# A change to a kernel

A Trainium2 kernel in raw Bass. Each change is traced through the code before it is run; then its result is given, and at the end why.

## The inputs

From the reference program:

~~~python
kernel_name = 'mk_dlrm_tower_d1_rec_r8_6b3d88'
~~~

The reference program's inputs, by name, type and shape:

~~~text
r_dense_features: float32 [512, 128]
ids: int32 [512, 26]
tbl_0: float32 [125000, 128]
tbl_1: float32 [1000, 128]
tbl_2: float32 [12500, 128]
tbl_3: float32 [1250, 128]
tbl_4: float32 [1250, 128]
tbl_5: float32 [1000, 128]
tbl_6: float32 [1000, 128]
tbl_7: float32 [1000, 128]
tbl_8: float32 [1250, 128]
tbl_9: float32 [1250, 128]
tbl_10: float32 [1250, 128]
tbl_11: float32 [1000, 128]
tbl_12: float32 [1000, 128]
tbl_13: float32 [12500, 128]
tbl_14: float32 [1000, 128]
tbl_15: float32 [1000, 128]
tbl_16: float32 [1250, 128]
tbl_17: float32 [1250, 128]
tbl_18: float32 [12500, 128]
tbl_19: float32 [12500, 128]
tbl_20: float32 [12500, 128]
tbl_21: float32 [12500, 128]
tbl_22: float32 [1000, 128]
tbl_23: float32 [1000, 128]
tbl_24: float32 [1000, 128]
tbl_25: float32 [1000, 128]
W_top1: float32 [479, 512]
b_top1: float32 [512]
W_top2: float32 [512, 256]
b_top2: float32 [256]
W_top3: float32 [256, 1]
~~~

## The kernel

This version passes the check below. Parts that the changes do not touch are left out, as marked.

~~~python
import concourse.bass as bass
from concourse import mybir
from contextlib import ExitStack
N_TABLES = 26
CHUNKS = 8
SELECTED = 12
def dlrm_tower_kernel(nc, ids, ids_rows, dense, sel_tables, tables, second, w1, w2, b2, w3, out):
    f32, f32r, i32 = mybir.dt.float32, mybir.dt.float32r, mybir.dt.int32
    ACT, ALU = mybir.ActivationFunctionType, mybir.AluOpType
    P = 128
    T = ids.shape[1]
    S = len(sel_tables)
    F = S + 1 + len(tables)
    M = len(tables)
    RP = sel_tables[0].shape[0] // CHUNKS
    R = F // 2
    Q = 4
    SLOT = 32
    SB = P // Q
    U = 4
    HB = SB // U
    NS = R + 1
    NK = -(-NS // Q)
    NG = -(-M // Q)
    H1, H2 = w1.shape[2], w2.shape[2]
    C1 = H1 // P
    HH, CH = H1 // 2, C1 // 2
    BP = T * P
    TB = 4
    BY_DMA = 3
    IB = 3
    HT = 4
    RB = 2
    GB = 3
    WS = 2
    WARM = 6
    WV = -(-(NK + 1) // WS)
    LEAD = RP - RP % 16
    table_parts = [slice(0, LEAD), slice(LEAD, RP)]
    HALF = CHUNKS * P // 2
    steps = [tuple(range(i, min(i + 2, S))) for i in range(0, S, 2)]
    NSTEP = len(steps)
    def step_of(i):
        return [n for n in range(NSTEP) if i in steps[n]][0]
    def group(q):
        return range(Q * q, min(Q * q + Q, M))
    def moved(t):
        return (t, "moved", None)
    groups = [(t, q) for t in (0, 1) for q in range(NG)]
    AFTER = [max(0, min(n - 1, NG)) for n in range(NSTEP + 1)]
    turns = groups + [moved(0)]
    for t in range(1, T - 1):
        turns += [(t + 1, 0), (t + 1, 1), (t - 1, None), (t + 1, 2), moved(t)] + [(t + 1, q) for q in range(3, NG)]
    turns += [(T - 2, None), moved(T - 1), (T - 1, 0, None), (T - 1, 1, None)]
    HN = BP // 2
    LAST = NSTEP - 1
    def turns_after(n):
        return turns[AFTER[n]:AFTER[n + 1]]
    BESIDE = turns.index(moved(0))
    bank_of = [4 + n % 2 if n < BESIDE else 3 + (n - BESIDE) % 3 for n in range(len(turns))]
    def user_before(n):
        return max([m for m in range(n) if bank_of[m] == bank_of[n]], default=None)
    def by_act(n):
        return n < AFTER[-1] or (turns[n][-1] is not None and turns[n][1] < 2)
    def act_turns(n):
        return len([m for m in range(n) if by_act(m)])
    def dve_turns(n):
        return n - act_turns(n)
    def loads(i):
        return sum(len(table_parts) if n < S else 1 for n in range(i % TB, i + 1, TB))
    def piece(i):
        return slice(WS * (i - S - 1), min(WS * (i - S), NK + 1))
    def by_dve(n, c):
        return (CHUNKS - 1) * n + c + 1
    def used(n, c):
        return CHUNKS * n + c + 1
    with ExitStack() as ctx:
        def sb(name, shape, dt=f32):
            return ctx.enter_context(nc.sbuf_tensor(name, shape, dt))
        def sem(name):
            return ctx.enter_context(nc.semaphore(name))
        ids_sb = sb("ids_sb", [P, T, M], i32)
        ids_short_rows = nc.dram_tensor("ids_short_rows", [S, BP], mybir.dt.int16).ap()
        ident = sb("ident", [P, P])
        ident_r = sb("ident_r", [S, S], f32r)
        rows = sb("rows", [P, RB, M, P])
# ... lines 87 to 102 left out
        picked = [sb(f"picked{i}", [P, NK, Q, SB]) for i in range(2)]
        sampled = [ids_bc[i][:, 0, :].rearrange("p (k n) -> p k n", k=NK) for i in range(2)]
        pairs_hi = [sb(f"pairs_hi{i}", [P, NK, P], f32r) for i in range(2)]
        ids_f = pairs_hi[0][0:S].rearrange("p k n -> p (k n)")
        pairs_lo = [sb(f"pairs_lo{i}", [P, NK, P], f32r) for i in range(2)]
        w1_room = onehots[:].rearrange("p c e n -> p (c e n)")
        def w1_piece(v, part):
            w = H1 * len(range(NK + 1)[piece(S + 1 + v)])
            return w1_room[:, 2 * WS * H1 * v + w * part:2 * WS * H1 * v + w * (part + 1)]
        def w1_at(part, k, cols=slice(0, H1)):
            return w1_piece(k // WS, part).rearrange("p (k n) -> p k n", n=H1)[:, k % WS, cols]
        w2_hi = sb("w2_hi", [P, C1, H2], f32r)
# ... lines 115 to 131 left out
        banks = ctx.enter_context(nc.psum_tensor("banks", [P, 8, H1], f32))
        l1_ps, l2_ps = banks[:, 6, :], banks[:, 7, :]
        l2_last = banks[:, 1, :]
        def bank(n, k):
            return banks[:, 2 * (n % 2) + k, :]
        def tr_ps(n):
            return banks[:, bank_of[n], :].rearrange("p (c n) -> p c n", n=P)
        def gram_ps(u):
            n = u % 2 if u < U else (u - U) % GB
            return banks[:, n, 0:HB * SLOT].rearrange("p (i g) -> p i g", g=SLOT)
        def user_of_gram_bank_before(u):
            return u - 2 if u < U + 2 else None if u == U + 2 else u - GB
        def l1_half(e):
            return l1_ps[:, 0:HH] if e == 0 else banks[:, 0, 0:HH]
        def tab_part(i, part):
            return (tab_lo if part else tab_hi)[i % HT][0:RP, :, :]
        def onehot(n, c):
            return onehots[0:RP, c, 0:len(steps[n]), :]
        def ids_of(n):
            return (ids_bc[n % 2] if n < BY_DMA else ids_bc_h[n % IB])[:, 0:len(steps[n]), :]
        def landed(n):
            return 16 * sum(len(steps[m]) for m in range(n, BY_DMA - 1, -IB))
# ... lines 154 to 182 left out
        zeroed = sem("zeroed")
        ident_ready = sem("ident_ready")
        pads_ready = sem("pads_ready")
        transposed = sem("transposed")
        turn_by_act = sem("turn_by_act")
        turn_by_dve = sem("turn_by_dve")
        dense_copied = sem("dense_copied")
        dense_hi_ready = sem("dense_hi_ready")
        dense_lo_ready = sem("dense_lo_ready")
        bias_hi_ready = sem("bias_hi_ready")
        bias_ready = sem("bias_ready")
        lower_ready = sem("lower_ready")
        ones_ready = sem("ones_ready")
        gram_done = sem("gram_done")
        second_ready = sem("second_ready")
        picked_by_act = sem("picked_by_act")
        picked_by_dve = sem("picked_by_dve")
        sampled_ready = sem("sampled_ready")
        pairs_hi_ready = sem("pairs_hi_ready")
        pairs_lo_ready = sem("pairs_lo_ready")
        layer1_done = sem("layer1_done")
        h1_ready = sem("h1_ready")
        layer2_done = sem("layer2_done")
        h1T_hi_ready = sem("h1T_hi_ready")
        sums_biased = sem("sums_biased")
        y_ready = sem("y_ready")
        y_turned = sem("y_turned")
        y_rows_ready = sem("y_rows_ready")
        stored = sem("stored")
        def turn_views(t, q):
            w = len(group(q))
            src = tr_ps(turns.index((t, q)))[:, 0:w, :].rearrange("p f n -> p n f")
            dst = feats[:, t, :, :, S + 1 + Q * q:S + 1 + Q * q + w].rearrange("p i s f -> p (i s) f")
            return src, dst
        def picked_views(t, h, which):
            src = gram_ps(U * t + h)[:, :, R * which:R * which + NS].rearrange("p i g -> p g i")
            dst = picked[t % 2][:, :, :, HB * h:HB * (h + 1)]
            return src, dst.rearrange("p k j i -> p (k j) i")[:, 0:NS, :]
        def moved_view(t):
            return tr_ps(turns.index(moved(t)))
        block = ctx.enter_context(nc.Block())
        @block.sync
        def _(sp):
            sp.dma_start(ids_i, ids_rows).then_inc(ids_rows_loaded, 16)
            for i in range(S + WV + 1):
                if i >= TB:
                    sp.wait_ge(lo_ready, i - TB + 1)
                if i < S:
                    src = sel_tables[i].rearrange("(p c) d -> p (c d)", c=CHUNKS)
                    if i == 0:
                        part = table_parts[0]
                        sp.dma_start(stage[0][part, 0:HALF], src[part, 0:HALF]).then_inc(half_loaded, 16)
                        sp.dma_start(stage[0][part, HALF:], src[part, HALF:]).then_inc(stage_loaded[0], 16)
                    else:
                        for part in table_parts:
                            sp.dma_start(stage[i % TB][part, :], src[part, :]).then_inc(stage_loaded[i % TB], 16)
                else:
                    src = w2 if i == S else w1[:, piece(i), :]
                    src = src.rearrange("p c n -> p (c n)")
                    sp.dma_start(stage[i % TB][:, 0:src.shape[1]], src).then_inc(stage_loaded[i % TB], 16)
                if i == 1:
                    sp.wait_ge(ids_short, 1)
# ... lines 245 to 257 left out
        def _(pool):
            nc.gpsimd.memset(ident[:], 0.0).then_inc(zeroed, 1)
            pool.wait_ge(zeroed, 1)
            nc.gpsimd.affine_select(out=ident[:], in_=ident[:], compare_op=ALU.not_equal, fill=1.0, base=0,
# ... lines 262 to 265 left out
            for t in range(T):
                for m in range(M):
                    if t >= RB and m % Q == 0:
                        pool.wait_ge(transposed, turns.index((t - RB, m // Q)) + 1)
                    nc.gpsimd.indirect_dma_start(
                        out=rows[:, t % RB, m, :], out_offset=None, in_=tables[m],
# ... lines 272 to 274 left out
        def _(pe):
            def warm_up(count):
                for _ in range(count):
                    nc.tensor.transpose(banks[:, 4, 0:P], ident[:], ident[:])
            def spread_ids(n):
                if n == 0:
                    pe.wait_ge(ids_float, 1)
                    pe.wait_ge(ident_r_ready, 1)
                else:
                    pe.wait_ge(ids_copied, n)
                if n == 1:
                    pe.wait_ge(second_ids_copied, 1)
                for k, i in enumerate(steps[n]):
                    last = nc.tensor.matmul(banks[:, 6 + k, :], ident_r[:, i:i + 1].to_broadcast([S, P]), ids_f,
                                            start=True, stop=True)
                last.then_inc(ids_spread, 1)
            def select_first():
                for k, part in ((0, 0), (0, 1), (1, 0), (1, 1)):
# ... lines 293 to 300 left out
                    for c in range(CHUNKS):
# ... lines 302 to 309 left out
                        if (k, part) == (1, 1):
                            last.then_inc(onehot_used, 1)
            def select_step(n):
                pe.wait_ge(hi_ready, steps[n][-1] + 1)
# ... lines 314 to 316 left out
                for c in range(CHUNKS):
# ... lines 318 to 321 left out
                    for k, i in enumerate(steps[n]):
                        for part in (0, 1):
                            last = nc.tensor.matmul(bank(n, k), tab_part(i, part)[:, c, :], onehots[0:RP, c, k, :],
                                                    start=(c == 0 and part == 0),
                                                    stop=(c == CHUNKS - 1 and part == 1))
                    last.then_inc(onehot_used, 1)
            def select_half(e, chunks=slice(0, CHUNKS)):
                n, cols = LAST, slice(HN * e, HN * (e + 1))
                if e == 0:
# ... lines 331 to 333 left out
                for c in range(CHUNKS)[chunks]:
# ... lines 335 to 340 left out
                    for k, i in enumerate(steps[n]):
                        for part in (0, 1):
                            last = nc.tensor.matmul(bank(n, k)[:, cols], tab_part(i, part)[:, c, :],
                                                    onehots[0:RP, c, k, cols], start=(c == 0 and part == 0),
                                                    stop=(c == CHUNKS - 1 and part == 1))
                    last.then_inc(onehot_used if e == 0 else second_used, 1)
            def free_turn(n):
                before = user_before(n)
                if before is None:
                    if bank_of[n] == 3:
                        pe.wait_ge(selected_copied, NSTEP + 1)
                elif by_act(before):
                    pe.wait_ge(turn_by_act, act_turns(before + 1))
                else:
                    pe.wait_ge(turn_by_dve, dve_turns(before + 1))
            def transpose_group(t, q):
                n = turns.index((t, q))
                pe.wait_ge(gathered[t][q], 16 * len(group(q)))
                free_turn(n)
                for c, m in enumerate(group(q)):
                    last = nc.tensor.transpose(tr_ps(n)[:, c, :], rows[:, t % RB, m, :], ident[:])
                last.then_inc(transposed, 1)
            def gram(t, h):
                u = U * t + h
# ... lines 365 to 367 left out
                if h == 0:
                    turned = [turns.index((t, q)) for q in range(NG)]
                    pe.wait_ge(turn_by_act, max(act_turns(n + 1) for n in turned if by_act(n)))
                    if t >= 1:
                        pe.wait_ge(turn_by_dve, max(dve_turns(n + 1) for n in turned if not by_act(n)))
                before = user_of_gram_bank_before(u)
                if before is None:
                    pe.wait_ge(selected_copied, NSTEP + 1)
                elif before >= 0:
                    pe.wait_ge(picked_by_dve, before + 1)
                for i in range(HB):
                    for s in range(Q):
                        x = feats[:, t, HB * h + i, s, 0:F]
                        last = nc.tensor.matmul(gram_ps(u)[SLOT * s:SLOT * s + F, i, 0:F], x, x, start=True, stop=True)
                last.then_inc(gram_done, 1)
            def move_picked(t):
                n = turns.index(moved(t))
                pe.wait_ge(sampled_ready, t + 1)
                free_turn(n)
                for k in range(NK):
                    last = nc.tensor.transpose(tr_ps(n)[:, k, :], sampled[t % 2][:, k, :], ident[:])
                last.then_inc(transposed, 1)
            def dense_products(t, acc, cols):
                nc.tensor.matmul(acc, dense_hi[:, t, :], w1_at(0, 0, cols), start=True, stop=False)
                nc.tensor.matmul(acc, dense_hi[:, t, :], w1_at(1, 0, cols), start=False, stop=False)
                nc.tensor.matmul(acc, dense_lo[:, t, :], w1_at(0, 0, cols), start=False, stop=False)
            def layer1_dense(t):
                if t == 0:
                    pe.wait_ge(ids_copied, BY_DMA)
                    pe.wait_ge(dense_lo_ready, 1)
                    pe.wait_ge(lo_ready, S + 2)
                else:
                    pe.wait_ge(h1_ready, t)
                dense_products(t, l1_ps, slice(0, H1))
            def layer1_hi(t, ks):
                pe.wait_ge(pairs_hi_ready, t + 1)
                for k in ks:
                    if t == 0:
                        pe.wait_ge(lo_ready, S + k // WS + 2)
                    x = pairs_hi[t % 2][:, k - 1, :]
                    nc.tensor.matmul(l1_ps, x, w1_at(0, k), start=False, stop=False)
                    nc.tensor.matmul(l1_ps, x, w1_at(1, k), start=False, stop=False)
            def layer1_lo(t):
                pe.wait_ge(turn_by_dve, dve_turns(turns.index(moved(t)) + 1))
                for k in range(1, NK + 1):
                    last = nc.tensor.matmul(l1_ps, pairs_lo[t % 2][:, k - 1, :], w1_at(0, k), start=False,
                                            stop=(k == NK))
                last.then_inc(layer1_done, 1)
            def transpose_hidden(t):
                n = turns.index((t, None))
                pe.wait_ge(h1_ready, t + 1)
                free_turn(n)
                for c in range(C1):
                    last = nc.tensor.transpose(tr_ps(n)[:, c, :], h1[t % 2][:, P * c:P * (c + 1)], ident[:])
                last.then_inc(transposed, 1)
            def layer2_start(t, acc):
                if t == 0:
                    pe.wait_ge(ids_copied, BY_DMA)
                    pe.wait_ge(lo_ready, S + 1)
                elif t < T - 1:
                    pe.wait_ge(sums_biased, t)
                else:
                    pe.wait_ge(bias_ready, 1)
                    pe.wait_ge(ones_ready, 1)
                    pe.wait_ge(picked_by_dve, U * t + 3)
                    nc.tensor.matmul(acc, ones[:], b2_rows[:], start=True, stop=False)
            def layer2_hi(t, acc, pieces=range(C1)):
                pe.wait_ge(h1T_hi_ready, t + (1 if pieces[0] == 0 else 2))
                for c in pieces:
                    nc.tensor.matmul(acc, h1T_hi[t % 2][:, c, :], w2_hi[:, c, :], start=(t < T - 1 and c == 0),
                                     stop=False)
                    nc.tensor.matmul(acc, h1T_hi[t % 2][:, c, :], w2_lo[:, c, :], start=False, stop=False)
            def layer2_lo(t, acc, pieces=range(C1)):
                n = turns.index((t, None) if t < T - 1 else (t, 0 if pieces[0] == 0 else 1, None))
                pe.wait_ge(turn_by_dve, dve_turns(n + 1))
                for c in pieces:
                    last = nc.tensor.matmul(acc, h1T_lo[t % 2][:, c, :], w2_hi[:, c, :], start=False,
                                            stop=(c == C1 - 1))
                if pieces[-1] == C1 - 1:
                    last.then_inc(layer2_done, 1)
            def layer2(t):
                layer2_start(t, l2_ps[:, 0:H2])
                layer2_hi(t, l2_ps[:, 0:H2])
                layer2_lo(t, l2_ps[:, 0:H2])
            def last_layer1_dense():
                pe.wait_ge(h1_ready, T - 1)
                dense_products(T - 1, l1_half(0), slice(0, HH))
                pe.wait_ge(picked_by_dve, U * (T - 1) + 2)
                dense_products(T - 1, l1_half(1), slice(HH, H1))
            def last_layer1_hi(e):
                pe.wait_ge(pairs_hi_ready, T)
                cols = slice(HH * e, HH * (e + 1))
                for k in range(1, NK + 1):
                    x = pairs_hi[(T - 1) % 2][:, k - 1, :]
                    nc.tensor.matmul(l1_half(e), x, w1_at(0, k, cols), start=False, stop=False)
                    nc.tensor.matmul(l1_half(e), x, w1_at(1, k, cols), start=False, stop=False)
            def last_layer1_lo(e):
                pe.wait_ge(turn_by_dve, dve_turns(turns.index(moved(T - 1)) + 1))
                cols = slice(HH * e, HH * (e + 1))
                for k in range(1, NK + 1):
                    last = nc.tensor.matmul(l1_half(e), pairs_lo[(T - 1) % 2][:, k - 1, :], w1_at(0, k, cols),
                                            start=False, stop=(k == NK))
                last.then_inc(layer1_done, 1)
            def last_transpose_hidden(e):
                n = turns.index((T - 1, e, None))
                pe.wait_ge(h1_ready, T + e)
                free_turn(n)
                for c in range(CH):
                    at = HH * e + P * c
                    last = nc.tensor.transpose(tr_ps(n)[:, c, :], h1[(T - 1) % 2][:, at:at + P], ident[:])
                last.then_inc(transposed, 1)
            pe.wait_ge(ident_ready, 1)
            warm_up(WARM)
            spread_ids(0)
            warm_up(WARM)
            for n in range(NSTEP):
# ... lines 484 to 494 left out
            transpose_group(1, 1)
            select_half(1, slice(0, 2))
            gram(0, 0)
            select_half(1, slice(2, 4))
            gram(0, 1)
            select_half(1, slice(4, 5))
            transpose_group(1, 2)
            gram(0, 2)
            select_half(1, slice(5, 6))
            transpose_group(1, 3)
            gram(0, 3)
            select_half(1, slice(6, CHUNKS))
            layer1_dense(0)
            for t in range(1, T):
                if t == 1:
                    move_picked(0)
                gram(t, 0)
                if t == 1:
                    transpose_group(2, 0)
                layer1_hi(t - 1, range(1, 3))
                gram(t, 1)
                layer1_hi(t - 1, range(3, NK + 1))
                gram(t, 2)
                layer1_lo(t - 1)
                gram(t, 3)
                if t == T - 1:
                    break
                if t >= 2:
                    transpose_group(t + 1, 0)
                transpose_group(t + 1, 1)
                transpose_hidden(t - 1)
                transpose_group(t + 1, 2)
                move_picked(t)
                layer1_dense(t)
                layer2_start(t - 1, l2_ps[:, 0:H2])
                layer2_hi(t - 1, l2_ps[:, 0:H2])
                for q in range(3, NG):
                    transpose_group(t + 1, q)
                layer2_lo(t - 1, l2_ps[:, 0:H2])
            transpose_hidden(T - 2)
            last_layer1_dense()
            layer2_start(T - 2, l2_ps[:, 0:H2])
            move_picked(T - 1)
            layer2_hi(T - 2, l2_ps[:, 0:H2])
            last_layer1_hi(0)
            last_layer1_lo(0)
            last_layer1_hi(1)
            last_transpose_hidden(0)
            last_layer1_lo(1)
            layer2_lo(T - 2, l2_ps[:, 0:H2])
            last_transpose_hidden(1)
            layer2_start(T - 1, l2_last[:, 0:H2])
            layer2_hi(T - 1, l2_last[:, 0:H2], range(0, CH))
            layer2_lo(T - 1, l2_last[:, 0:H2], range(0, CH))
            layer2_hi(T - 1, l2_last[:, 0:H2], range(CH, C1))
            layer2_lo(T - 1, l2_last[:, 0:H2], range(CH, C1))
            pe.wait_ge(y_ready, T)
            nc.tensor.matmul(l1_ps[0:T, 0:P], y[:], ident[:], start=True, stop=True).then_inc(y_turned, 1)
        @block.scalar
        def _(act):
            def copy_ids(n):
                act.wait_ge(ids_spread, n + 1)
                if n >= 2:
                    act.wait_ge(onehot_by_dve, by_dve(n - 2, CHUNKS - 2))
                    act.wait_ge(onehot_by_act, n - 1)
                w = 1 if n == 0 else len(steps[n])
                nc.scalar.activation(ids_of(n)[:, 0:w, :], banks[:, 6:6 + w, :], ACT.Copy).then_inc(ids_copied, 1)
            def load_ids(n):
                act.wait_ge(ids_kept, 16)
                if n >= BY_DMA + IB:
                    act.wait_ge(onehot_by_dve, by_dve(n - IB, CHUNKS - 2))
                    act.wait_ge(distance_ready, n - IB + 1)
                for k, i in enumerate(steps[n]):
                    act.dma_start(ids_bc_h[n % IB][:, k, :], ids_short_rows[i, :].partition_broadcast(P)).then_inc(
                        ids_landed[n % IB], 16)
            def make_hi(i):
                act.wait_ge(stage_loaded[i % TB], 16 * loads(i))
                if i == S:
                    nc.scalar.activation(w2_hi[:].rearrange("p c n -> p (c n)"), stage[i % TB][:],
                                         ACT.Copy).then_inc(hi_ready, 1)
                    return
                if i >= S:
                    act.wait_ge(second_used, min(WS * (i - S), NK + 1))
                    dst = w1_piece(i - S - 1, 0)
                    nc.scalar.activation(dst, stage[i % TB][:, 0:dst.shape[1]], ACT.Copy).then_inc(hi_ready, 1)
                    return
                if i >= HT:
                    act.wait_ge(onehot_used, used(step_of(i - HT), CHUNKS - 1))
                src = stage[i % TB][0:RP, :].rearrange("p (c d) -> p c d", d=P)
                first = CHUNKS // 2 if i == 0 else 0
                nc.scalar.activation(tab_part(i, 0)[:, first:, :], src[:, first:, :], ACT.Copy).then_inc(hi_ready, 1)
            def make_first_half_hi():
                act.wait_ge(half_loaded, 16 * len(table_parts))
                src = stage[0][0:RP, :].rearrange("p (c d) -> p c d", d=P)
                nc.scalar.activation(tab_part(0, 0)[:, 0:CHUNKS // 2, :], src[:, 0:CHUNKS // 2, :],
                                     ACT.Copy).then_inc(half_hi_ready, 1)
            def make_first_last_onehot(k):
                if k == 0:
                    act.wait_ge(row_numbers, 2)
                    act.wait_ge(ids_copied, 1)
                else:
                    act.wait_ge(second_ids_copied, 1)
                nc.scalar.activation(distance[0:RP, k, :], ids_bc[0][0:RP, k, :], ACT.Abs, scale=-1.0,
                                     bias=row_of[:, CHUNKS - 1:CHUNKS]).then_inc(
                    first_distance if k == 0 else distance_ready, 1)
                act.wait_ge(first_distance if k == 0 else distance_ready, 1)
                nc.scalar.activation(onehots[0:RP, CHUNKS - 1, k, :], distance[0:RP, k, :], ACT.Relu, scale=-1.0,
                                     bias=1.0).then_inc(first_by_act if k == 0 else onehot_by_act, 1)
            def make_distance(n):
                act.wait_ge(onehot_by_act, n)
                if n == 1:
                    act.wait_ge(first_by_act, 1)
                if n < BY_DMA:
                    act.wait_ge(ids_copied, n + 1)
                else:
                    act.wait_ge(ids_landed[n % IB], landed(n))
                nc.scalar.activation(distance[0:RP, 0:len(steps[n]), :], ids_of(n)[0:RP], ACT.Abs, scale=-1.0,
                                     bias=row_of[:, CHUNKS - 1:CHUNKS]).then_inc(distance_ready, 1)
            def make_last_onehot(n):
                act.wait_ge(distance_ready, n + 1)
                act.wait_ge(onehot_used, used(n - 1, CHUNKS - 1))
                nc.scalar.activation(onehot(n, CHUNKS - 1), distance[0:RP, 0:len(steps[n]), :], ACT.Relu, scale=-1.0,
                                     bias=1.0).then_inc(onehot_by_act, 1)
            def copy_selected(n, e=None):
                if e is None or e == 0:
                    act.wait_ge(onehot_used, used(n, CHUNKS - 1))
                else:
                    act.wait_ge(second_used, CHUNKS)
                w, first = len(steps[n]), steps[n][0]
                cols = slice(0, BP) if e is None else slice(HN * e, HN * (e + 1))
                src = banks[:, 2 * (n % 2):2 * (n % 2) + w, cols].rearrange("p f n -> p n f")
                dst = feats[:, :, :, :, first:first + w].rearrange("p t i s f -> p (t i s) f")[:, cols, :]
                nc.scalar.activation(dst, src, ACT.Copy).then_inc(selected_copied, 1)
            def hidden_hi(t, e=None):
                n = turns.index((t, None) if e is None else (t, e, None))
                pieces = slice(0, C1) if e is None else slice(CH * e, CH * (e + 1))
                act.wait_ge(transposed, n + 1)
                if t >= 2:
                    act.wait_ge(layer2_done, t - 1)
                dst = h1T_hi[t % 2][:, pieces, :]
                nc.scalar.activation(dst, tr_ps(n)[:, 0:dst.shape[1], :], ACT.Copy).then_inc(h1T_hi_ready, 1)
            def copy_turn(t, q):
                n = turns.index((t, q))
                if not by_act(n):
                    return
                act.wait_ge(transposed, n + 1)
                src, dst = turn_views(t, q)
                nc.scalar.activation(dst, src, ACT.Copy).then_inc(turn_by_act, 1)
            def copy_picked(t, h):
                act.wait_ge(gram_done, U * t + h + 1)
                if t >= 2:
                    act.wait_ge(sampled_ready, t - 1)
                src, dst = picked_views(t, h, 0)
                nc.scalar.activation(dst, src, ACT.Copy).then_inc(picked_by_act, 1)
            def split_hi(t):
                act.wait_ge(transposed, turns.index(moved(t)) + 1)
                if t >= 2:
                    act.wait_ge(layer1_done, t - 1)
                nc.scalar.activation(pairs_hi[t % 2][:], moved_view(t), ACT.Copy).then_inc(pairs_hi_ready, 1)
            def copy_dense():
                act.wait_ge(dense_loaded, 16)
                nc.scalar.activation(feats[:, :, :, :, S].rearrange("p t i s -> p (t i s)"),
                                     dense_sb[:].rearrange("p t n -> p (t n)"), ACT.Copy).then_inc(dense_copied, 1)
                nc.scalar.activation(dense_hi[:].rearrange("d t (s i) -> d t s i", s=Q),
                                     dense_sb[:].rearrange("d t (i s) -> d t s i", s=Q), ACT.Copy).then_inc(
                    dense_hi_ready, 1)
            def prepare_bias():
                act.wait_ge(small_loaded, 48)
                nc.scalar.activation(b2_hi[:], b2_sb[:], ACT.Copy).then_inc(bias_hi_ready, 1)
                nc.scalar.activation(ones[:], ident[0:2, :], ACT.Relu, scale=0.0, bias=1.0).then_inc(ones_ready, 1)
            def relu1(t):
                act.wait_ge(layer1_done, t + 1)
                if t >= 2:
                    act.wait_ge(transposed, turns.index((t - 2, None)) + 1)
                nc.scalar.activation(h1[t % 2], l1_ps, ACT.Relu).then_inc(h1_ready, 1)
            def last_relu1(e):
                act.wait_ge(layer1_done, T + e)
                if e == 0:
                    act.wait_ge(transposed, turns.index((T - 3, None)) + 1)
                nc.scalar.activation(h1[(T - 1) % 2][:, HH * e:HH * (e + 1)], l1_half(e), ACT.Relu).then_inc(
                    h1_ready, 1)
# ... lines 676 to 717 left out
            make_hi(S + 2)
            split_hi(0)
            copy_turn(2, 0)
            make_hi(S + WV)
            prepare_bias()
            for t in range(1, T):
                copy_picked(t, 0)
                copy_picked(t, 1)
                copy_picked(t, 2)
                relu1(t - 1)
                copy_picked(t, 3)
                if t == T - 1:
                    break
                if t >= 2:
                    copy_turn(t + 1, 0)
                copy_turn(t + 1, 1)
                hidden_hi(t - 1)
                split_hi(t)
            hidden_hi(T - 2)
            split_hi(T - 1)
            last_relu1(0)
            hidden_hi(T - 1, 0)
            last_relu1(1)
            hidden_hi(T - 1, 1)
        @block.vector
        def _(dve):
            def make_lo(i):
                dve.wait_ge(hi_ready, i + 1)
                if i == S:
                    nc.vector.tensor_tensor(w2_lo[:].rearrange("p c n -> p (c n)"), stage[i % TB][:],
                                            w2_hi[:].rearrange("p c n -> p (c n)").bitcast(f32),
                                            ALU.subtract).then_inc(lo_ready, 1)
                    return
                if i >= S:
                    hi, lo = w1_piece(i - S - 1, 0), w1_piece(i - S - 1, 1)
                    nc.vector.tensor_tensor(lo, stage[i % TB][:, 0:hi.shape[1]], hi.bitcast(f32),
                                            ALU.subtract).then_inc(lo_ready, 1)
                    return
                if i >= HT:
                    dve.wait_ge(onehot_used, used(step_of(i - HT), CHUNKS - 1))
                src = stage[i % TB][0:RP, :].rearrange("p (c d) -> p c d", d=P)
                nc.vector.tensor_tensor(tab_part(i, 1), src, tab_part(i, 0).bitcast(f32), ALU.subtract).then_inc(
                    lo_ready, 1)
            def make_onehots(n):
                if n < BY_DMA:
                    dve.wait_ge(ids_copied, n + 1)
                else:
                    dve.wait_ge(ids_landed[n % IB], landed(n))
                for c in range(CHUNKS - 1):
                    dve.wait_ge(onehot_used, used(n - 1, c))
                    nc.vector.tensor_scalar(onehot(n, c), ids_of(n)[0:RP], row_of[:, c:c + 1], None,
                                            ALU.is_equal).then_inc(onehot_by_dve, 1)
            def make_first_onehots(k):
                if k == 0:
                    dve.wait_ge(row_numbers, 2)
                    dve.wait_ge(ids_copied, 1)
                else:
                    dve.wait_ge(second_ids_copied, 1)
                for c in range(CHUNKS - 1):
                    nc.vector.tensor_scalar(onehots[0:RP, c, k, :], ids_bc[0][0:RP, k, :], row_of[:, c:c + 1], None,
                                            ALU.is_equal).then_inc(first_by_dve if k == 0 else onehot_by_dve, 1)
            def copy_turn(t, q):
                n = turns.index((t, q))
                if by_act(n):
                    return
                dve.wait_ge(transposed, n + 1)
                src, dst = turn_views(t, q)
                nc.vector.tensor_copy(dst, src).then_inc(turn_by_dve, 1)
            def copy_picked(t, h):
                if t + h == 0:
                    dve.wait_ge(second_ready, 1)
                dve.wait_ge(picked_by_act, U * t + h + 1)
                src, dst = picked_views(t, h, 1)
                at = second_of[:].rearrange("p k j -> p (k j)")[:, 0:NS]
                nc.vector.copy_predicated(dst, at.unsqueeze(2).to_broadcast(list(src.shape)), src).then_inc(
                    picked_by_dve, 1)
            def order_by_sample(t):
                if t == 0:
                    dve.wait_ge(pads_ready, 1)
                    dve.wait_ge(onehot_used, used(BY_DMA - 1, CHUNKS - 1))
                if t >= 2:
                    dve.wait_ge(transposed, turns.index(moved(t - 2)) + 1)
                dve.wait_ge(picked_by_dve, U * (t + 1))
                nc.vector.transpose(sampled[t % 2].rearrange("p k n -> p (k n)"),
                                    picked[t % 2][:].rearrange("p k j i -> p (k j i)")).then_inc(sampled_ready, 1)
            def split_lo(t):
                dve.wait_ge(pairs_hi_ready, t + 1)
                if t >= 2:
                    dve.wait_ge(layer1_done, t - 1)
                nc.vector.tensor_tensor(pairs_lo[t % 2][:], moved_view(t), pairs_hi[t % 2][:].bitcast(f32),
                                        ALU.subtract).then_inc(turn_by_dve, 1)
            def hidden_lo(t, e=None):
                n = turns.index((t, None) if e is None else (t, e, None))
                pieces = slice(0, C1) if e is None else slice(CH * e, CH * (e + 1))
                dve.wait_ge(h1T_hi_ready, t + 1 + (e or 0))
                if t >= 2:
                    dve.wait_ge(layer2_done, t - 1)
                dst, hi = h1T_lo[t % 2][:, pieces, :], h1T_hi[t % 2][:, pieces, :]
                nc.vector.tensor_tensor(dst, tr_ps(n)[:, 0:dst.shape[1], :], hi.bitcast(f32),
                                        ALU.subtract).then_inc(turn_by_dve, 1)
            def finish(t):
                if t == 0:
                    dve.wait_ge(small_loaded, 48)
                else:
                    dve.wait_ge(y_ready, t)
                dve.wait_ge(layer2_done, t + 1)
                acc = l2_last[:, 0:H2]
                if t < T - 1:
                    nc.vector.tensor_tensor(biased, l2_ps[:, 0:H2], b2_bc, ALU.add).then_inc(sums_biased, 1)
                    dve.wait_ge(sums_biased, t + 1)
                    acc = biased
                nc.vector.scalar_tensor_tensor(h2w3, acc, 0.0, w3_bc[:], ALU.max, ALU.mult,
                                               accum_out=y[:, t:t + 1]).then_inc(y_ready, 1)
            dve.wait_ge(row_numbers, 1)
            nc.vector.tensor_copy(row_of[:], row_of_i[:]).then_inc(row_numbers, 1)
            dve.wait_ge(ident_ready, 1)
            nc.vector.tensor_copy(ident_r[:], ident[0:S, 0:S]).then_inc(ident_r_ready, 1)
            nc.vector.tensor_scalar(minus_lower[:], ident[0:2, 1:2], -1.0, None, ALU.mult).then_inc(lower_ready, 1)
            dve.wait_ge(ids_rows_loaded, 16)
            nc.vector.tensor_copy(ids_f, ids_i).then_inc(ids_float, 1)
            nc.vector.tensor_copy(ids_h, ids_i).then_inc(ids_short, 1)
            dve.wait_ge(ids_spread, 1)
            nc.vector.tensor_copy(ids_bc[0][:, 1, :], banks[:, 7, :]).then_inc(second_ids_copied, 1)
            make_first_onehots(0)
            make_lo(0)
# ... lines 843 to 851 left out
            for i in range(2):
                last = nc.vector.memset(picked[i][:, NK - 1, 2:Q, :], 1.0)
            last.then_inc(pads_ready, 1)
            dve.wait_ge(second_loaded, 16)
            nc.vector.tensor_copy(second_of[:], second_sb[:].rearrange("p j k -> p k j")).then_inc(second_ready, 1)
            dve.wait_ge(dense_hi_ready, 1)
            nc.vector.tensor_tensor(dense_lo[:].rearrange("d t (s i) -> d t s i", s=Q),
                                    dense_sb[:].rearrange("d t (i s) -> d t s i", s=Q),
                                    dense_hi[:].bitcast(f32).rearrange("d t (s i) -> d t s i", s=Q),
                                    ALU.subtract).then_inc(dense_lo_ready, 1)
            make_lo(S)
            copy_picked(0, 0)
# ... lines 864 to 866 left out
            copy_picked(0, 2)
            copy_turn(1, 3)
            copy_picked(0, 3)
            order_by_sample(0)
            make_lo(S + 2)
            split_lo(0)
            make_lo(S + WV)
            dve.wait_ge(bias_hi_ready, 1)
            dve.wait_ge(lower_ready, 1)
            nc.vector.scalar_tensor_tensor(b2_rows[:], b2_hi[:].bitcast(f32), minus_lower[:, 0:1], b2_sb[:], ALU.mult,
                                           ALU.add).then_inc(bias_ready, 1)
            for t in range(1, T):
                copy_picked(t, 0)
                if t >= 2:
                    finish(t - 2)
                copy_picked(t, 1)
                copy_picked(t, 2)
                copy_picked(t, 3)
                order_by_sample(t)
                if t == T - 1:
                    break
                hidden_lo(t - 1)
                copy_turn(t + 1, 2)
                split_lo(t)
                copy_turn(t + 1, 3)
            hidden_lo(T - 2)
            split_lo(T - 1)
            hidden_lo(T - 1, 0)
            finish(T - 2)
            hidden_lo(T - 1, 1)
            finish(T - 1)
            dve.wait_ge(y_turned, 1)
            nc.vector.tensor_copy(y_rows.rearrange("t (i s) -> t s i", s=Q),
                                  l1_ps[0:T, 0:P].rearrange("t (s i) -> t s i", s=Q)).then_inc(y_rows_ready, 1)
def kernel(**inputs):
    import numpy as np
    import concourse.bacc as bacc
    from concourse import mybir
    from concourse.bass_utils import run_bass_kernel_spmd as run
    P, F, Q = 128, N_TABLES + 1, 4
    nc = bacc.Bacc("TRN2", target_bir_lowering=False, num_devices=1)
    arrays = {}
    def give(name, a):
        a = np.ascontiguousarray(a)
        arrays[f"in_{name}"] = a
        return nc.dram_tensor(f"in_{name}", a.shape, mybir.dt.from_np(a.dtype), kind="ExternalInput").ap()
    ids = np.asarray(inputs["ids"])
    B = ids.shape[0]
# ... lines 915 to 924 left out
    R = F // 2
    NK = -(-(R + 1) // Q)
    w1 = np.zeros((P, NK + 1, W1.shape[1]), W1.dtype)
    second = np.zeros((Q, 32, Q, NK), np.int32)
    row = {pair: n for n, pair in enumerate((f, g) for f in range(F) for g in range(f + 1, F))}
# ... lines 930 to 946 left out
    out = nc.dram_tensor("out_0", (B, 1), mybir.dt.float32, kind="ExternalOutput").ap()
# ... lines 948 to 952 left out
~~~

## The check

Each version is built for the chip and then run in the instruction-level simulator with its race detector on. The run must end, and the outputs must be finite and agree with the reference within bounds. A version can fail by a data race, a semaphore race, a deadlock, NaN or inf, wrong values, a read of memory that it has not written, or a refusal by the build. The simulator fills memory that was never written with NaN and refuses most reads of bytes that still belong to an earlier tile.

## Change 1, to the kernel above

~~~diff
--- before.py
+++ after.py
@@ -46,12 +46,14 @@
         return range(Q * q, min(Q * q + Q, M))
     def moved(t):
         return (t, "moved", None)
+    REST = (T - 1, "rest", None)
+    HK = NK // 2
     groups = [(t, q) for t in (0, 1) for q in range(NG)]
     AFTER = [max(0, min(n - 1, NG)) for n in range(NSTEP + 1)]
     turns = groups + [moved(0)]
     for t in range(1, T - 1):
         turns += [(t + 1, 0), (t + 1, 1), (t - 1, None), (t + 1, 2), moved(t)] + [(t + 1, q) for q in range(3, NG)]
-    turns += [(T - 2, None), moved(T - 1), (T - 1, 0, None), (T - 1, 1, None)]
+    turns += [(T - 2, None), moved(T - 1), REST, (T - 1, 0, None), (T - 1, 1, None)]
     HN = BP // 2
     LAST = NSTEP - 1
     def turns_after(n):
@@ -198,6 +200,8 @@
         picked_by_act = sem("picked_by_act")
         picked_by_dve = sem("picked_by_dve")
         sampled_ready = sem("sampled_ready")
+        half_sampled = sem("half_sampled")
+        half_pairs_hi_ready = sem("half_pairs_hi_ready")
         pairs_hi_ready = sem("pairs_hi_ready")
         pairs_lo_ready = sem("pairs_lo_ready")
         layer1_done = sem("layer1_done")
@@ -387,6 +391,16 @@
                 for k in range(NK):
                     last = nc.tensor.transpose(tr_ps(n)[:, k, :], sampled[t % 2][:, k, :], ident[:])
                 last.then_inc(transposed, 1)
+            def move_last(half):
+                n = turns.index(REST if half else moved(T - 1))
+                if half == 0:
+                    pe.wait_ge(half_sampled, 1)
+                else:
+                    pe.wait_ge(sampled_ready, T)
+                free_turn(n)
+                for k in range(HK):
+                    last = nc.tensor.transpose(tr_ps(n)[:, k, :], sampled[(T - 1) % 2][:, HK * half + k, :], ident[:])
+                last.then_inc(transposed, 1)
             def dense_products(t, acc, cols):
                 nc.tensor.matmul(acc, dense_hi[:, t, :], w1_at(0, 0, cols), start=True, stop=False)
                 nc.tensor.matmul(acc, dense_hi[:, t, :], w1_at(1, 0, cols), start=False, stop=False)
@@ -432,7 +446,7 @@
                     pe.wait_ge(picked_by_dve, U * t + 3)
                     nc.tensor.matmul(acc, ones[:], b2_rows[:], start=True, stop=False)
             def layer2_hi(t, acc, pieces=range(C1)):
-                pe.wait_ge(h1T_hi_ready, t + (1 if pieces[0] == 0 else 2))
+                pe.wait_ge(h1T_hi_ready, t + (2 if t == T - 1 and pieces[0] > 0 else 1))
                 for c in pieces:
                     nc.tensor.matmul(acc, h1T_hi[t % 2][:, c, :], w2_hi[:, c, :], start=(t < T - 1 and c == 0),
                                      stop=False)
@@ -455,14 +469,17 @@
                 pe.wait_ge(picked_by_dve, U * (T - 1) + 2)
                 dense_products(T - 1, l1_half(1), slice(HH, H1))
             def last_layer1_hi(e):
-                pe.wait_ge(pairs_hi_ready, T)
                 cols = slice(HH * e, HH * (e + 1))
                 for k in range(1, NK + 1):
+                    if k <= HK:
+                        pe.wait_ge(half_pairs_hi_ready, 1)
+                    else:
+                        pe.wait_ge(pairs_hi_ready, T)
                     x = pairs_hi[(T - 1) % 2][:, k - 1, :]
                     nc.tensor.matmul(l1_half(e), x, w1_at(0, k, cols), start=False, stop=False)
                     nc.tensor.matmul(l1_half(e), x, w1_at(1, k, cols), start=False, stop=False)
             def last_layer1_lo(e):
-                pe.wait_ge(turn_by_dve, dve_turns(turns.index(moved(T - 1)) + 1))
+                pe.wait_ge(turn_by_dve, dve_turns(turns.index(REST) + 1))
                 cols = slice(HH * e, HH * (e + 1))
                 for k in range(1, NK + 1):
                     last = nc.tensor.matmul(l1_half(e), pairs_lo[(T - 1) % 2][:, k - 1, :], w1_at(0, k, cols),
@@ -534,9 +551,11 @@
             transpose_hidden(T - 2)
             last_layer1_dense()
             layer2_start(T - 2, l2_ps[:, 0:H2])
-            move_picked(T - 1)
-            layer2_hi(T - 2, l2_ps[:, 0:H2])
+            move_last(0)
+            layer2_hi(T - 2, l2_ps[:, 0:H2], range(0, CH))
+            move_last(1)
             last_layer1_hi(0)
+            layer2_hi(T - 2, l2_ps[:, 0:H2], range(CH, C1))
             last_layer1_lo(0)
             last_layer1_hi(1)
             last_transpose_hidden(0)
@@ -651,6 +670,12 @@
                 if t >= 2:
                     act.wait_ge(layer1_done, t - 1)
                 nc.scalar.activation(pairs_hi[t % 2][:], moved_view(t), ACT.Copy).then_inc(pairs_hi_ready, 1)
+            def split_last_hi(half):
+                n = turns.index(REST if half else moved(T - 1))
+                act.wait_ge(transposed, n + 1)
+                act.wait_ge(layer1_done, T - 2)
+                nc.scalar.activation(pairs_hi[(T - 1) % 2][:, HK * half:HK * (half + 1), :], tr_ps(n)[:, 0:HK, :],
+                                     ACT.Copy).then_inc(pairs_hi_ready if half else half_pairs_hi_ready, 1)
             def copy_dense():
                 act.wait_ge(dense_loaded, 16)
                 nc.scalar.activation(feats[:, :, :, :, S].rearrange("p t i s -> p (t i s)"),
@@ -734,7 +759,8 @@
                 hidden_hi(t - 1)
                 split_hi(t)
             hidden_hi(T - 2)
-            split_hi(T - 1)
+            split_last_hi(0)
+            split_last_hi(1)
             last_relu1(0)
             hidden_hi(T - 1, 0)
             last_relu1(1)
@@ -800,6 +826,24 @@
                 dve.wait_ge(picked_by_dve, U * (t + 1))
                 nc.vector.transpose(sampled[t % 2].rearrange("p k n -> p (k n)"),
                                     picked[t % 2][:].rearrange("p k j i -> p (k j i)")).then_inc(sampled_ready, 1)
+            def order_last_by_sample():
+                dve.wait_ge(transposed, turns.index(moved(T - 3)) + 1)
+                dve.wait_ge(picked_by_dve, U * T)
+                src = picked[(T - 1) % 2][:].rearrange("p k j i -> p k (j i)")
+                for ks, ready in ((slice(0, HK), half_sampled), (slice(HK, NK), sampled_ready)):
+                    nc.vector.transpose(sampled[(T - 1) % 2][:, ks, :].rearrange("p k n -> p (k n)"),
+                                        src[:, ks, :].rearrange("p k n -> p (k n)")).then_inc(ready, 1)
+            def split_last_lo(half):
+                if half == 0:
+                    dve.wait_ge(half_pairs_hi_ready, 1)
+                else:
+                    dve.wait_ge(pairs_hi_ready, T)
+                dve.wait_ge(layer1_done, T - 2)
+                ks = slice(HK * half, HK * (half + 1))
+                src = tr_ps(turns.index(REST if half else moved(T - 1)))[:, 0:HK, :]
+                nc.vector.tensor_tensor(pairs_lo[(T - 1) % 2][:, ks, :], src,
+                                        pairs_hi[(T - 1) % 2][:, ks, :].bitcast(f32),
+                                        ALU.subtract).then_inc(turn_by_dve, 1)
             def split_lo(t):
                 dve.wait_ge(pairs_hi_ready, t + 1)
                 if t >= 2:
@@ -882,15 +926,17 @@
                 copy_picked(t, 1)
                 copy_picked(t, 2)
                 copy_picked(t, 3)
-                order_by_sample(t)
                 if t == T - 1:
                     break
+                order_by_sample(t)
                 hidden_lo(t - 1)
                 copy_turn(t + 1, 2)
                 split_lo(t)
                 copy_turn(t + 1, 3)
+            order_last_by_sample()
             hidden_lo(T - 2)
-            split_lo(T - 1)
+            split_last_lo(0)
+            split_last_lo(1)
             hidden_lo(T - 1, 0)
             finish(T - 2)
             hidden_lo(T - 1, 1)
~~~

### Trace

1. The hunks, in order.
- Constants: `REST = (T - 1, "rest", None)` and `HK = NK // 2` are added, and `turns` gains REST after `moved(T - 1)`, which shifts `bank_of` for the last hidden turns.
- Semaphores `half_sampled` and `half_pairs_hi_ready` are added.
- PE: `move_last(half)` is added (sampled[1], two PSUM banks, `transposed`).
- PE: `layer2_hi` has a new threshold on `h1T_hi_ready`.
- PE: `last_layer1_hi` waits per k, and `last_layer1_lo` waits for REST.
- PE tail: the second half of layer2_hi(T-2) moves behind `last_layer1_hi(0)`.
- ACT: `split_last_hi` is added and called twice in place of `split_hi(T - 1)`.
- DVE: `order_last_by_sample` and `split_last_lo` are added; `order_by_sample(t)` moves below the break.

2. Sizes. F = 27 and S = 12, so M = 14, R = 13, NS = 14, NK = 4, NG = 4, HK = 2. `ids_f` is NK*P = 512 wide and feeds a matmul over BP ids, so BP = 512 and T = 4. H1 fills a bank at 512, so C1 = 4 and CH = 2. NSTEP = 6 and AFTER[-1] = 4. Two halves of HK = 2 cover all four k.

3. Turn numbers. Groups take 0-7 and moved(0) is 8. For t=1: (2,0)9, (2,1)10, (0,None)11, (2,2)12, moved(1)13, (2,3)14. For t=2: (3,0)15, (3,1)16, (1,None)17, (3,2)18, moved(2)19, (3,3)20. Then (2,None)21, moved(3)22, REST 23, (3,0,None)24, (3,1,None)25. Does PE raise `transposed` in that order? The tail issues transpose_hidden(2), move_last(0), move_last(1), last_transpose_hidden(0), last_transpose_hidden(1), which is 21 to 25. The order matches.

4. `by_act` for REST: its last entry is None, so `turns[n][-1] is not None` stops the comparison of a string with 2, and REST counts as DVE's. DVE's closing increments of `turn_by_dve` are hidden_lo(2)=21, split_last_lo(0)=22, split_last_lo(1)=23, hidden_lo(3,0)=24, hidden_lo(3,1)=25. The counts agree with the issue order on one in-order engine.

5. Banks, `3 + (n - 8) % 3`: 20→3, 21→4, 22→5, 23→3, 24→4, 25→5. Can PE overwrite a bank still being read?
- Turn 22: previous user 19, moved(2); split_lo(2) is awaited, and it itself waited for ACT's split_hi(2).
- Turn 23: previous user 20, read by DVE copy_turn(3,3), awaited as dve_turns(21).
- Turn 24: previous user 21; hidden_lo(2) is awaited, and it follows hidden_hi(2) through `h1T_hi_ready`.
- Turn 25: previous user 22; split_last_lo(0) is awaited, and it follows split_last_hi(0) through `half_pairs_hi_ready`.
Each reuse is closed by `free_turn`. ACT on bank 3 (second half) beside DVE on bank 5 (first half) concerns different banks, and the Trainium skill's PSUM page makes only the same bank and quadrant a collision.

6. `order_last_by_sample`. It waits `transposed` ≥ 14, so move_picked(1), the last reader of sampled[1], has finished. It waits `picked_by_dve` ≥ 16, covering all four copy_predicated of t=3, even on the same engine. The source view is [128, 4, 128]; each part is flattened to [128, 256]. Does splitting change the values? The Trainium skill's Vector page says DVE transposes 32×32 blocks independently, and 256 is a multiple of 32, so each block keeps its place. Operands stay SBUF to SBUF. The pads in k=3 come from the memset as before.

7. `sampled_ready`. order_by_sample(0), (1), (2) give 3: the moved call still runs for t=1 and t=2 since the break is only at t=3. The second transpose gives 4, and move_last(1) waits `T` = 4. Its read of k=2,3 is ordered. move_last(0) waits `half_sampled` ≥ 1 and reads k=0,1 while DVE writes k=2,3, disjoint columns. ACT's copy_picked(3, h) waits `sampled_ready` ≥ 2, from order_by_sample(1), which is earlier on DVE than copy_picked(3,0); no cycle arises.

8. `split_last_hi`. The waits are `transposed` ≥ 23 or 24 and `layer1_done` ≥ 2, i.e. layer1_lo(1) done, which was the last user of pairs_lo[1]; on PE it comes after layer1_hi(1), which reads pairs_hi[1], and it had waited for DVE's split_lo(1). `pairs_hi_ready` goes 1, 2, 3 from split_hi(0..2), then 4 from the second half; PE waits `pairs_hi_ready, T` = 4 for k=3,4 and `half_pairs_hi_ready` for k=1,2 (indices 0,1). Both halves of the k loop are written before being read. ACT may write indices 2,3 while PE reads 0,1; the bytes differ.

9. `split_last_lo` reads PSUM once and SBUF once, so the one-PSUM-input rule holds. It follows ACT's write of the same half. `last_layer1_lo` waits dve_turns(24), which includes turn 23, so both pairs_lo halves are written.

10. `layer2_hi`. h1T_hi_ready: hidden_hi(0)=1, (1)=2, (2)=3, (3,0)=4, (3,1)=5. For t=2 with pieces 2,3 the new condition gives 3, which hidden_hi(2) supplies; the old one would have asked for 4. For t=3 the values are 4 and 5. `start` is true only for c==0 at t=2, so the second part adds. The intervening writes use bank 3 (turn 23) and bank 6 (l1_half 0); bank 7's written-bits stay intact.

11. Is there a cycle in the tail?
- DVE reaches order_last after picking t=3 and finish(1), all fed by earlier PE work, including layer2_lo(1).
- PE passes transpose_hidden(2), last_layer1_dense, and layer2_start(2), which needs sums_biased 2 from finish(1).
- PE issues move_last(0), needs hidden_hi(2), then move_last(1); ACT has hidden_hi(2) before split_last_hi(0), and that needs only turn 22 and layer1_done 2, from layer1_lo(1).
- last_layer1_hi(0) needs split_last_hi(1), which needs turn 23, already issued.
- DVE goes hidden_lo(2), then both splits; last_layer1_lo(0) follows, raising layer1_done to 4 for last_relu1(0).
- h1_ready 4 releases turn 24; hidden_hi(3,0) and hidden_lo(3,0) follow. layer2_lo(2) then raises layer2_done to 3 for finish(2).
Every wait points at work already ahead of it on the other queue.

12. Remaining consumers. last_relu1(1) waits layer1_done 5 and last_transpose_hidden(1) waits h1_ready 5, both supplied. l2_last in bank 1 still waits picked_by_dve 15, and l1_half(1) in bank 0 still waits 14. Gram and the select functions are partly left out, but the diff leaves their bodies alone. No buffer grows.

13. Forecast: a pass. The riskiest new access is the reuse of bank 5 by turn 25 after the half split on turn 22; `pe.wait_ge(turn_by_dve, dve_turns(before + 1))` closes it. The split transpose is next, closed by its block-aligned cut and its two semaphores. No ordering gap, cycle or miscount was found.

Verdict before the run: it passes the check (chance of passing: 94 in 100).

### Result

The version passed the check. It also gave the right result on a Trainium2 chip.

## Why change 1 passed

A near version failed with a data race:

~~~text
PsumBankConflict: PSUM bank conflict (core 0): Activation READ(banks) and the earlier PE WRITE(banks) both use PSUM bank 5, partitions 0-31, and nothing orders them: the earlier instruction is PE instruction #917 and engine Activation is only synchronized with PE instructions through #911.
Prior Instruction I-1394 :  PE Matmult out=[dt.float32@banks_set+2944:[[4096, 128], [1, 128]]] in=[dt.float32@ident_set:[[128, 128], [1, 128]], dt.float32@ids_bc1_set+384:[[1024, 128], [1, 128]]] start_tensor_calc=True stop_tensor_calc=True is_transpose=True tile_size=(128, 128) tile_position=(0, 0)  update:S[transposed]++1
[cut]
~~~

From that version to this one (the hunks that bear on the fault; 4 others are left out):

~~~diff
--- before.py
+++ after.py
@@ -47,4 +47,6 @@
     def moved(t):
         return (t, "moved", None)
+    REST = (T - 1, "rest", None)
+    HK = NK // 2
     groups = [(t, q) for t in (0, 1) for q in range(NG)]
     AFTER = [max(0, min(n - 1, NG)) for n in range(NSTEP + 1)]
@@ -52,8 +54,7 @@
     for t in range(1, T - 1):
         turns += [(t + 1, 0), (t + 1, 1), (t - 1, None), (t + 1, 2), moved(t)] + [(t + 1, q) for q in range(3, NG)]
-    turns += [(T - 2, None), moved(T - 1), (T - 1, 0, None), (T - 1, 1, None)]
+    turns += [(T - 2, None), moved(T - 1), REST, (T - 1, 0, None), (T - 1, 1, None)]
     HN = BP // 2
     LAST = NSTEP - 1
-    HK = NK // 2
     def turns_after(n):
         return turns[AFTER[n]:AFTER[n + 1]]
@@ -393,13 +393,13 @@
                 last.then_inc(transposed, 1)
             def move_last(half):
-                n = turns.index(moved(T - 1))
+                n = turns.index(REST if half else moved(T - 1))
                 if half == 0:
                     pe.wait_ge(half_sampled, 1)
-                    free_turn(n)
                 else:
                     pe.wait_ge(sampled_ready, T)
-                for k in range(NK)[HK * half:HK * half + HK]:
-                    last = nc.tensor.transpose(tr_ps(n)[:, k, :], sampled[(T - 1) % 2][:, k, :], ident[:])
-                last.then_inc(half_moved if half == 0 else transposed, 1)
+                free_turn(n)
+                for k in range(HK):
+                    last = nc.tensor.transpose(tr_ps(n)[:, k, :], sampled[(T - 1) % 2][:, HK * half + k, :], ident[:])
+                last.then_inc(transposed, 1)
             def dense_products(t, acc, cols):
                 nc.tensor.matmul(acc, dense_hi[:, t, :], w1_at(0, 0, cols), start=True, stop=False)
@@ -672,12 +672,9 @@
                 nc.scalar.activation(pairs_hi[t % 2][:], moved_view(t), ACT.Copy).then_inc(pairs_hi_ready, 1)
             def split_last_hi(half):
-                if half == 0:
-                    act.wait_ge(half_moved, 1)
-                    act.wait_ge(layer1_done, T - 2)
-                else:
-                    act.wait_ge(transposed, turns.index(moved(T - 1)) + 1)
-                ks = slice(HK * half, HK * half + HK)
-                nc.scalar.activation(pairs_hi[(T - 1) % 2][:, ks, :], moved_view(T - 1)[:, ks, :], ACT.Copy).then_inc(
-                    half_pairs_hi_ready if half == 0 else pairs_hi_ready, 1)
+                n = turns.index(REST if half else moved(T - 1))
+                act.wait_ge(transposed, n + 1)
+                act.wait_ge(layer1_done, T - 2)
+                nc.scalar.activation(pairs_hi[(T - 1) % 2][:, HK * half:HK * (half + 1), :], tr_ps(n)[:, 0:HK, :],
+                                     ACT.Copy).then_inc(pairs_hi_ready if half else half_pairs_hi_ready, 1)
             def copy_dense():
                 act.wait_ge(dense_loaded, 16)
~~~

The easiest place to break is the overlap of the two half moves: PE writes the second half's transposes while ACT copies the first half out of PSUM. The PSUM page of the Trainium skill gives the rule: two engines conflict per bank and 32-partition quadrant, not per address.

What keeps it right is the extra entry `REST`, with `n = turns.index(REST if half else moved(T - 1))`. moved(3) is turn 22, bank 3 + 14 % 3 = 5; REST is turn 23, bank 3 + 15 % 3 = 3. `free_turn(n)` now runs for both halves, so bank 3 is taken only after turn 20's reader has finished.

The near version used `n = turns.index(moved(T - 1))` for both halves. Its message names bank 5 and `banks_set+2944`, which is 5 × 512 + 384: the block k = 3, read from `ids_bc1_set+384`. So the PE write is the last transpose of the second half. The reader is likely `split_last_hi(0)`, whose wait on `half_moved` covered only the first half. The columns, 0-255 and 384-511, do not meet, yet bank and partitions 0-31 do. The printed gap #911 to #917 fits four layer2 matmuls and two transposes, if each counts once.

The trace in hindsight. The forecast was right. Steps 3 and 5 decided it: they put turn 22 in bank 5 and turn 23 in bank 3 and close each reuse with `free_turn`.

Step 4 is false in "hidden_lo(2)=21, split_last_lo(0)=22" and the three after them as increments of `turn_by_dve`: 21 to 25 are turn indices. Ten of the turns are ACT's, so the semaphore reaches 12 to 16; dve_turns(24) is 14. The order it argues still holds.

Step 13 names turn 25's reuse of bank 5 as riskiest; the near run broke instead between the two halves of the move, which step 5 had covered.

The pass settles that the simulator met no deadlock in the reordered tail, which step 11 argued, and no race there. The left-out body lines were set aside, not guessed.

To carry over. When one PSUM evacuation is split so that PE fills the second half while another engine reads the first, check that the halves lie in different banks or in different 32-partition quadrants, and that each bank is taken only after its earlier readers have finished; disjoint columns of one bank and quadrant do not suffice.
